# A change to a kernel

A Trainium2 kernel in raw Bass. Each change is traced through the code before it is run; then its result is given, and at the end why.

## The inputs

From the reference program:

~~~python
kernel_name = 'mk_adaln_d1_jaxref_r8_56bee1'
~~~

The reference program's inputs, by name, type and shape:

~~~text
L0_attn_x: float32 [1, 2048, 256]
L0_attn_q_w: float32 [256, 256]
L0_attn_k_w: float32 [256, 256]
L0_attn_v_w: float32 [256, 256]
L0_attn_g_w: float32 [256, 256]
L0_attn_out_w: float32 [256, 256]
L0_attn_fc1_w: float32 [256, 1024]
L0_attn_fc1_b: float32 [1024]
L0_attn_fc2_w: float32 [1024, 256]
L0_attn_fc2_b: float32 [256]
L0_attn_retn_norm_w: float32 [256]
L0_attn_final_norm_w: float32 [256]
L0_ffn_gate_w: float32 [16, 256]
L0_ffn_expert_gate_up: float32 [16, 352, 256]
L0_ffn_expert_down: float32 [16, 256, 176]
L0_ffn_shared_gate_up: float32 [1408, 256]
L0_ffn_shared_down: float32 [256, 704]
L0_ffn_shared_gate_vec: float32 [1, 256]
L0_c: float32 [1, 256]
L0_wmod: float32 [256, 1536]
~~~

## The kernel

This version passes the check below. Parts that the changes do not touch are left out, as marked.

~~~python
from contextlib import ExitStack
import numpy as np
import concourse.bass as bass
from concourse import mybir
F32 = mybir.dt.float32
F32R = mybir.dt.float32r
ALU = mybir.AluOpType
ACT = mybir.ActivationFunctionType
AX = mybir.AxisListType
P = 128
N = 2048
E = 256
KB = E // P
NT = N // P
# ... lines 15 to 20 left out
NX = 16
NR = NX + 1
TOPK = 4
I = 176
IT = I - P
GU = 2 * I
# ... lines 27 to 29 left out
ROW = E + 4
SPARE = N * TOPK
G = 512
NG = N // G
TPG = G // P
EPS = 1e-5
TINY = float(np.finfo(np.float32).tiny)
# ... lines 37 to 71 left out
def build(nc, io, out):
    ctx = ExitStack()
    dram = {n: nc.dram_tensor(n, shape, F32, kind="Internal").ap() for n, shape in (
        ("dispatched", (ETILES * P, ROW)), ("results", (N * TOPK + 4 * P, E)), ("x3_rows", (N, E)), ("x4_rows", (N, E)))}
    with ctx:
# ... lines 77 to 89 left out
        def wait(eng, s, value):
            if isinstance(value, int) and value <= 0:
                return
            eng.wait_ge(s, value)
# ... lines 94 to 102 left out
        with ExitStack() as routed:
            with ExitStack() as attended:
# ... lines 105 to 114 left out
                rows = sb("rows", [P, NT, ROW], side="right")
# ... lines 116 to 118 left out
                logits = sb("logits", [P, NT, NR], side="right")
                order = sb("order", [P, NT, NX], side="right")
                chosen = sb("chosen", [P, NT, NX], side="right")
                before_tile = sb("before_tile", [P, NT + 1, NX], side="right")
                ebefore = sb("ebefore", [P, NX, NX], side="right")
# ... lines 124 to 130 left out
            shared_and_dispatch(nc, io, scopes, sb, sem, wait, alone, bank, gb, weights, tile_expert, h3T, rows, logits,
                                order, chosen, before_tile, ebefore, wsg, wgu, dram, s_filled, s_down)
            release_sems()
        experts_and_combine(nc, io, scopes, sb, sem, wait, alone, bank, ident, gb, weights, tile_expert, wgu, rows, dram, s_down, out)
def setup_and_attention(nc, io, scopes, sb, sem, wait, alone, bank, ident, neghalf, eps, modb, gb, h_all, x2T, wf1, wf2):
    with ExitStack() as local:
# ... lines 137 to 181 left out
        on, osq, og = sb("on", [P, H, DH]), sb("osq", [P, H, DH]), sb("og", [P, H, DH])
# ... lines 183 to 191 left out
        S = {n: sem("s_" + n) for n in names}
# ... lines 193 to 229 left out
        def _(act):
            for dst, name in TABLES:
                src = io[name]
                act.dma_start(dst[tuple([slice(None)] * len(dst.shape))], src).then_inc(S["tables"], 16)
# ... lines 234 to 240 left out
            for k, cols, scale in QKVG:
                nc.scalar.activation(wq[0][:, k, cols], wq32[:, k, cols], ACT.Identity, scale=scale[:, k:k + 1]).then_inc(S["wq_hi"], 1)
# ... lines 243 to 275 left out
            def evacuate_q(t, p):
                wait(act, S["sc_ps"], per(4, t - 1))
                for b in range(2):
                    act.wait_ge(S["qT_ps"], per(2, t) - 1 + b)
                    for half in range(2):
                        rows = slice(64 * half, 64 * half + 64)
                        nc.scalar.copy(qbd[rows, 4 * b:4 * b + 4, P * half:P * half + P],
                                       b_s[b][rows, :].rearrange("p (j s) -> p j s", s=P)).then_inc(S["q_ev"], 1)
# ... lines 284 to 303 left out
            def split_x2T(t, p):
                act.wait_ge(S["x2T_ps"], per(1, t))
                nc.scalar.copy(x2T[0][:, :, bass.ds(t * P, P)], b_hT[:, 0:E].rearrange("p (k s) -> p k s", s=P)).then_inc(S["x2_hi"], 1)
# ... lines 307 to 323 left out
        def _(pool):
# ... lines 325 to 332 left out
            for p in range(2):
                nc.gpsimd.tensor_copy(vs[:, p, :, DH:DH + 1], vdecay[:, :].unsqueeze(2)).then_inc(S["prep"], 1)
# ... lines 335 to 337 left out
            def rms_scale(src, ready, tmp, tmp_name, dst, dst_name, t, p, reader):
                pool.wait_ge(S[ready], per(1, t))
                nc.gpsimd.tensor_tensor(tmp, src, eps[:, 0:tmp.shape[1]], ALU.add).then_inc(S[tmp_name], 1)
# ... lines 341 to 346 left out
            def modulate(t, p):
                pool.wait_ge(S["xn"], per(1, t))
                wait(pool, S["h"], per(1, t - 1))
                nc.gpsimd.tensor_tensor(hm[:, :], xn[:, p, :], modb[:, 1, :], ALU.mult).then_inc(S["hm"], 1)
                pool.wait_ge(S["hm"], per(1, t))
                nc.gpsimd.tensor_tensor(h_all[:, t, :], hm[:, :], modb[:, 0, :], ALU.add).then_inc(S["h"], 1)
            def rms_h(t, p):
                rms_scale(ssq[:, p, :], "ssq", mse[:, p, :], "mse", rms[:, p, :], "rms", t, p, "hr")
            def rope_add(t, p):
                pool.wait_ge(S["rope"], per(3, t))
                wait(pool, S["st_ps"], per(1, t - 2))
                nc.gpsimd.tensor_tensor(qk[:, p, :, :], rot1[:, :, :], rot2[:, :, :], ALU.add).then_inc(S["qk"], 1)
            def decay_q(t, p):
                pool.wait_ge(S["qk"], per(1, t))
                wait(pool, S["qsT_ps"], per(1, t - 1))
                nc.gpsimd.tensor_tensor(qs[:, :].rearrange("p (h d) -> p h d", d=DH), qk[:, p, 0:H, :],
                                        qdecay[:, :].unsqueeze(2).broadcast_to([P, H, DH]), ALU.mult).then_inc(S["qs"], 1)
            def decay_v(t, p):
                pool.wait_ge(S["v"], per(1, t))
                wait(pool, S["st_ps"], per(1, t - 2))
                nc.gpsimd.tensor_tensor(vs[:, p, :, 0:DH], vpad[:, p, :, 0:DH],
                                        vdecay[:, :].unsqueeze(2).broadcast_to([P, H, DH]), ALU.mult).then_inc(S["vs"], 1)
            def decay_state(t, p):
                wait(pool, S["state"], per(1, t - 1))
                nc.gpsimd.tensor_tensor(state_old[:, :, :], state[:, :, 0:DH + 1], sdecay[:, :, :], ALU.mult).then_inc(S["st_old"], 1)
            def gate_o(t, p):
# ... lines 373 to 375 left out
                nc.gpsimd.tensor_tensor(og[:, :, :], on[:, :, :], sg[:, p, :].rearrange("p (h d) -> p h d", d=DH), ALU.mult).then_inc(S["og"], 1)
            def rms_o(t, p):
                pool.wait_ge(S["oms"], per(1, t))
                nc.gpsimd.tensor_tensor(omse[:, :], oms[:, :], eps[:, :], ALU.add).then_inc(S["omse"], 1)
# ... lines 380 to 382 left out
            def scale_o(t, p):
# ... lines 384 to 386 left out
                nc.gpsimd.tensor_tensor(y[:, p, :].rearrange("p (h d) -> p h d", d=DH), og[:, :, :],
                                        orms[:, :].unsqueeze(2).broadcast_to([P, H, DH]), ALU.mult).then_inc(S["y"], 1)
# ... lines 389 to 407 left out
        def _(dve):
# ... lines 409 to 414 left out
            nc.vector.tensor_scalar(rwk[:, :], rw[:, :], float(DH) ** -0.5, None, ALU.mult).then_inc(S["rwk"], 1)
# ... lines 416 to 424 left out
            nc.vector.tensor_scalar(modb[:, 4, :], modb[:, 4, :], 1.0, None, ALU.add).then_inc(S["gates"], 1)
            for n, (k, cols, scale) in enumerate(QKVG):
                dve.wait_ge(S["wq_hi"], n + 1)
                nc.vector.scalar_tensor_tensor(wq[1][:, k, cols], wq32[:, k, cols], scale[:, k:k + 1], wq[0][:, k, cols].bitcast(F32),
                                               ALU.mult, ALU.subtract).then_inc(S["wq_lo"], 1)
            dve.wait_ge(S["tables"], ALL_TABLES)
            dve.wait_ge(S["prep"], PREP)
            def low_weights(t):
                if t == 0:
                    dve.wait_ge(S["wo_hi"], 1)
                    nc.vector.tensor_tensor(wo[1][:, :, :], wo32[:, :, :], wo[0][:, :, :].bitcast(F32), ALU.subtract).then_inc(S["wo_lo"], 1)
                if t == 1:
                    dve.wait_ge(S["w2_in"], 16)
                    dve.wait_ge(S["gates"], 1)
                    nc.vector.tensor_tensor(w2_32, w2_32, modb[:, 2, :].unsqueeze(1).broadcast_to([P, FB, E]), ALU.mult).then_inc(S["w2_ga"], 1)
                    dve.wait_ge(S["w2_hi"], 1)
                    nc.vector.tensor_tensor(wf2[1][:, :, :], w2_32, wf2[0][:, :, :].bitcast(F32), ALU.subtract).then_inc(S["w2_lo"], 1)
                if t == 2:
                    dve.wait_ge(S["decay_in"], 16)
                if t == 3:
                    for k in range(KB):
                        dve.wait_ge(S["w1_hi"], k + 1)
                        nc.vector.scalar_tensor_tensor(wf1[1][:, k, :], w1_32[:, k, :], fw[:, k:k + 1], wf1[0][:, k, :].bitcast(F32),
                                                       ALU.mult, ALU.subtract).then_inc(S["w1_lo"], 1)
            def stats(t, p):
# ... lines 450 to 456 left out
                nc.vector.tensor_scalar(ve[:, p, :], mv[:, p, 1:2], EPS, None, ALU.add).then_inc(S["ve"], 1)
            def normalise(t, p):
                dve.wait_ge(S["rstd"], per(1, t))
                wait(dve, S["hm"], per(1, t - 2))
                nc.vector.tensor_scalar(xn[:, p, :], xt[:, p, :], mv[:, p, 0:1], rstd[:, p, :], ALU.subtract, ALU.mult).then_inc(S["xn"], 1)
            def scale_h(t, p):
                dve.wait_ge(S["rms"], per(1, t))
                wait(dve, S["hT_ps"], per(1, t - 2))
                nc.vector.tensor_scalar(hr[:, p, :], h_all[:, t, :], rms[:, p, :], None, ALU.mult).then_inc(S["hr"], 1)
            def split_hT(t, p):
                dve.wait_ge(S["hT_hi"], per(1, t))
                wait(dve, S["vg_ps"], per(1, t - 2))
                nc.vector.tensor_tensor(hT[1][:, p, :, :].rearrange("p k s -> p (k s)"), b_hT[:, 0:E],
                                        hT[0][:, p, :, :].bitcast(F32).rearrange("p k s -> p (k s)"), ALU.subtract).then_inc(S["hT_lo"], 1)
            def rope(t, p):
# ... lines 472 to 476 left out
                nc.vector.tensor_tensor(rot1[:, :, :], heads, cos[:, t, :].unsqueeze(1).broadcast_to([P, 2 * H, DH]), ALU.mult).then_inc(S["rope"], 1)
                sn = sin[:, t, :].rearrange("p (d two) -> p d two", two=2)
                for e in range(2):
                    nc.vector.tensor_tensor(r2[:, :, :, e], odd_even[:, :, :, 1 - e],
                                            sn[:, :, e].unsqueeze(1).broadcast_to([P, 2 * H, DH // 2]), ALU.mult).then_inc(S["rope"], 1)
            def split_qk(t, p):
                for n in range(2):
                    dve.wait_ge(S["qk_hi"], per(2, t) - 1 + n)
                    nc.vector.tensor_tensor(LO[n], twice(qk[:, p, n * H:n * H + H, :]), HI[n].bitcast(F32), ALU.subtract).then_inc(S["qk_lo"], 1)
# ... lines 486 to 490 left out
            def mask(t, p):
                wait(dve, S["o_ps"], per(1, t - 1))
                for b in range(4):
                    dve.wait_ge(S["sc_ps"], per(4, t) - 3 + b)
                    nc.vector.tensor_tensor(probs[:, 4 * b:4 * b + 4, :], b_s[b][:, :].rearrange("p (h s) -> p h s", s=P),
                                            decay[:, 4 * b:4 * b + 4, :], ALU.mult).then_inc(S["probs"], 1)
            def update_state(t, p):
                dve.wait_ge(S["st_ps"], per(1, t))
                nc.vector.tensor_tensor(state_new[:, :, :], b_vg[:, 0:H * (DH + 1)].rearrange("p (h d) -> p h d", d=DH + 1),
                                        smask[:, :, :], ALU.mult).then_inc(S["st_new"], 1)
# ... lines 501 to 503 left out
                nc.vector.tensor_tensor(state[:, :, 0:DH + 1], state_new[:, :, :], state_old[:, :, :], ALU.add).then_inc(S["state"], 1)
            def normalise_o(t, p):
                dve.wait_ge(S["oTT_ps"], per(1, t))
                o = b_hT[:, :].rearrange("p (h d) -> p h d", d=STRIP)
                nc.vector.tensor_reduce(rabs[:, :], o[:, :, DH:DH + 1], AX.X, ALU.max, apply_absolute_value=True).then_inc(S["rabs"], 1)
# ... lines 509 to 515 left out
                nc.vector.tensor_tensor(on[:, :, :], o[:, :, 0:DH], rden[:, :].unsqueeze(2).broadcast_to([P, H, DH]), ALU.mult).then_inc(S["on"], 1)
            def mean_square_o(t, p):
                dve.wait_ge(S["osq"], per(1, t))
                wait(dve, S["omse"], per(1, t - 1))
                nc.vector.tensor_reduce(oms[:, :], osq[:, :, :], AX.X, ALU.add).then_inc(S["oms"], 1)
            def split_yT(t, p):
                dve.wait_ge(S["yT_hi"], per(1, t))
                wait(dve, S["out_ps"], per(1, t - 1))
                nc.vector.tensor_tensor(yT[1][:, :, :].rearrange("p k s -> p (k s)"), b_vg[:, 0:E],
                                        yT[0][:, :, :].bitcast(F32).rearrange("p k s -> p (k s)"), ALU.subtract).then_inc(S["yT_lo"], 1)
            def residual(t, p):
                dve.wait_ge(S["out_ps"], per(1, t))
                nc.vector.tensor_tensor(h_all[:, t, :], b_qk[:, 0:E], h_all[:, t, :], ALU.add).then_inc(S["x2"], 1)
            def scale_x2(t, p):
                dve.wait_ge(S["rms2"], per(1, t))
                wait(dve, S["x2T_ps"], per(1, t - 2))
                nc.vector.tensor_scalar(x2r[:, p, :], h_all[:, t, :], rms2[:, p, :], None, ALU.mult).then_inc(S["x2r"], 1)
            def split_x2T(t, p):
                dve.wait_ge(S["x2_hi"], per(1, t))
                cols = bass.ds(t * P, P)
                nc.vector.tensor_tensor(x2T[1][:, :, cols], b_hT[:, 0:E].rearrange("p (k s) -> p k s", s=P),
                                        x2T[0][:, :, cols].bitcast(F32), ALU.subtract).then_inc(S["x2_lo"], 1)
# ... lines 538 to 558 left out
        def _(pe):
# ... lines 560 to 596 left out
            def transpose_qk(t, p):
                wait(pe, S["probs"], per(4, t - 1))
                for n, done in enumerate(("qT_ps", "kT_ps")):
                    pe.wait_ge(S["qk_lo"], per(2, t) - 1 + n)
                    for j in range(PAIRS):
                        src = qk2[:, n * H + 2 * j:n * H + 2 * j + 2, :, :].bitcast(F32).rearrange("p h part d -> p (h part d)")
                        tr = nc.tensor.transpose(b_s[2 * n + j // 4][:, (j % 4) * P:(j % 4) * P + P], src, ident[:, :])
                        if j % 4 == 3:
                            tr.then_inc(S[done], 1)
# ... lines 606 to 685 left out
def mlp(nc, io, scopes, sb, sem, wait, alone, bank, ident, neghalf, eps, modb, h_all, x2T, wf1, wf2, h3T,
        rows, logits, order, chosen, before_tile, ebefore, wsg, dram, s_filled):
    with ExitStack() as local:
# ... lines 689 to 698 left out
        versus = early[:, TPG * E:(TPG + 2) * E].rearrange("p (t e x) -> p t e x", t=2, x=NX)
        stage = early[:, 0:2 * KB * GU].rearrange("p (c k n) -> p c k n", c=2, k=KB)
# ... lines 701 to 704 left out
        names = """st_in0 st_in1 w_hi w_lo zeros spare_in fill gab xb b2in wr_in x_in0 x_in1 x_in2 x_in3 res1 res2 res f_ps act a_hi a_lo fc2 x3
            st6 mv ve rstd xn hm h3 tr_ps h32 hi lo lg_ps lg versus ahead order chosen start before
            x3_out row_out0 row_out1 row_out2 row_out3 tab_in""".split()
        S = {n: sem("m_" + n) for n in names}
# ... lines 709 to 716 left out
        def chunk(n):
            cols = slice(n * GU, n * GU + GU)
            return stage[:, n % 2, :, :], [w[:, :, cols] for w in wsg]
# ... lines 720 to 725 left out
        def _(sp):
# ... lines 727 to 732 left out
            def store(t, i):
# ... lines 734 to 736 left out
                sp.dma_start(rows[:, t, 0:E], h3[:, i, :]).then_inc(S[f"row_out{i}"], 16)
            sp.dma_start(ebefore[:, :, :], io["t_before"]).then_inc(S["tab_in"], 16)
            sp.dma_start(spare[:, :], io["t_spare"]).then_inc(S["spare_in"], 16)
            x3_tiles = dram["x3_rows"].rearrange("(t p) e -> t p e", p=P)
            for i in range(TPG):
                load_x(0, i)
            unused = dram["dispatched"].rearrange("(m r p) c -> m p r c", r=4, p=P)
# ... lines 744 to 753 left out
            def body(g, first):
                fill_rows(g)
                if not first:
# ... lines 757 to 768 left out
        def _(pool):
# ... lines 770 to 772 left out
            nc.gpsimd.tensor_copy(fill[:, :, E:E + 1].bitcast(mybir.dt.int32), spare[:, :].unsqueeze(2)).then_inc(S["fill"], 1)
            pool.wait_ge(S["b2in"], 32)
            def gate_x2(g, i):
                t = g * TPG + i
                wait(pool, S["x3"], per(1, t - TPG))
                nc.gpsimd.tensor_tensor(res[:, i, :], h_all[:, t, :], modb[:, 2, :], ALU.mult).then_inc(S["res1"], 1)
            def residual(g, i):
# ... lines 780 to 782 left out
                nc.gpsimd.tensor_tensor(res[:, i, :], res[:, i, :], xt[:, i, :], ALU.add).then_inc(S["res"], 1)
            def add_bias(g, i):
                pool.wait_ge(S[f"x_in{i}"], g * 16 + 16)
                nc.gpsimd.tensor_tensor(xt[:, i, :], xt[:, i, :], b2[:, :], ALU.add).then_inc(S["xb"], 1)
# ... lines 787 to 790 left out
            def modulate(g, i):
                t, p = g * TPG + i, i % 2
                pool.wait_ge(S["xn"], per(1, t))
                nc.gpsimd.tensor_tensor(xn[:, p, :], xn[:, p, :], modb[:, 4, :], ALU.mult).then_inc(S["hm"], 1)
# ... lines 795 to 797 left out
                nc.gpsimd.tensor_tensor(h3[:, i, :], xn[:, p, :], modb[:, 3, :], ALU.add).then_inc(S["h3"], 1)
            nc.gpsimd.tensor_tensor(b2[:, :], b2[:, :], modb[:, 2, :], ALU.mult).then_inc(S["gab"], 1)
            pool.wait_ge(S["gab"], 1)
            def body(g, first):
                for i in range(TPG):
                    add_bias(g, i)
                if not first:
# ... lines 805 to 818 left out
        def _(act):
# ... lines 820 to 828 left out
            def evacuate(g, i):
# ... lines 830 to 835 left out
                nc.scalar.copy(h3T[0][:, :, bass.ds(t * P, P)], hT32[:, p, :, :]).then_inc(S["hi"], 1)
            def body(g, first):
                for b in range(FB):
                    gelu(g, b)
                    if first and b < SCH:
# ... lines 841 to 843 left out
                    if not first and b >= TAIL:
# ... lines 845 to 849 left out
        def _(dve):
            nc.vector.memset(before_tile[:, 0, :], 0.0).then_inc(S["start"], 1)
            dve.wait_ge(S["start"], 1)
            dve.wait_ge(S["tab_in"], 16)
            def split(g, b):
                n = g * FB + b
                dve.wait_ge(S["a_hi"], n + 1)
                nc.vector.tensor_tensor(a1[1][:, b % RING, :], act1[:, b % 2, :], a1[0][:, b % RING, :].bitcast(F32), ALU.subtract).then_inc(S["a_lo"], 1)
            def add_residual(g, i):
# ... lines 859 to 861 left out
                nc.vector.tensor_tensor(h_all[:, t, :], outs[i // 2][:, (i % 2) * E:(i % 2) * E + E], res[:, i, :], ALU.add).then_inc(S["x3"], 1)
            def stats(g, i):
# ... lines 864 to 871 left out
                nc.vector.tensor_scalar(ve[:, p, :], mv[:, p, 1:2], EPS, None, ALU.add).then_inc(S["ve"], 1)
            def normalise(g, i):
# ... lines 874 to 876 left out
                nc.vector.tensor_scalar(xn[:, p, :], h_all[:, t, :], mv[:, p, 0:1], rstd[:, p, :], ALU.subtract, ALU.mult).then_inc(S["xn"], 1)
            def low_part(g, i):
                t, p = g * TPG + i, i % 2
                dve.wait_ge(S["hi"], per(1, t))
                cols = bass.ds(t * P, P)
                nc.vector.tensor_tensor(h3T[1][:, :, cols], hT32[:, p, :, :], h3T[0][:, :, cols].bitcast(F32), ALU.subtract).then_inc(S["lo"], 1)
            def keep_logits(g, i):
                t = g * TPG + i
                dve.wait_ge(S["lg_ps"], per(1, t))
                nc.vector.tensor_copy(logits[:, t, :], b_lg[:, 0:NR]).then_inc(S["lg"], 1)
            def compare(g, h):
                t, u = g * TPG + 2 * h, g * 2 + h
                two = bass.ds(t, 2)
                dve.wait_ge(S["lg"], t + 2)
                nc.vector.tensor_tensor(versus[:, :, :, :], logits[:, two, 0:NX].unsqueeze(2).broadcast_to([P, 2, NX, NX]),
                                        logits[:, two, 0:NX].unsqueeze(3).broadcast_to([P, 2, NX, NX]), ALU.subtract).then_inc(S["versus"], 1)
                dve.wait_ge(S["versus"], u + 1)
                nc.vector.scalar_tensor_tensor(versus[:, :, :, :], ebefore[:, :, :].unsqueeze(1).broadcast_to([P, 2, NX, NX]), -TINY,
                                               versus[:, :, :, :], ALU.mult, ALU.is_lt).then_inc(S["ahead"], 1)
            def choose(g, h):
                t, u = g * TPG + 2 * h, g * 2 + h
                two = bass.ds(t, 2)
                dve.wait_ge(S["ahead"], u + 1)
                nc.vector.tensor_reduce(order[:, two, :], versus[:, :, :, :], AX.X, ALU.add).then_inc(S["order"], 1)
                dve.wait_ge(S["order"], u + 1)
                nc.vector.tensor_scalar(chosen[:, two, :], order[:, two, :], TOPK - 0.5, None, ALU.is_lt).then_inc(S["chosen"], 1)
                dve.wait_ge(S["chosen"], u + 1)
                for n in range(2):
                    wait(dve, S["before"], t + n)
                    nc.vector.tensor_tensor(before_tile[:, bass.ds(t + n + 1, 1), :], before_tile[:, bass.ds(t + n, 1), :],
                                            chosen[:, bass.ds(t + n, 1), :], ALU.add).then_inc(S["before"], 1)
# ... lines 908 to 912 left out
            def body(g, first):
                for b in range(FB):
                    if first and 0 < b <= SCH:
                        st, dst = chunk(b - 1)
                        dve.wait_ge(S["w_hi"], b)
                        nc.vector.tensor_tensor(dst[1], st, dst[0].bitcast(F32), ALU.subtract).then_inc(S["w_lo"], 1)
                    if not first and b == SKEW:
# ... lines 920 to 922 left out
                    if not first and b >= SKEW and b <= SKEW + TPG:
                        finish(g - 1, b - SKEW)
                    if not first and b >= TAIL:
                        low_part(g - 1, b - TAIL)
                    if not first and b > TAIL:
                        keep_logits(g - 1, b - TAIL - 1)
                    if not first and b == FB - 2:
                        compare(g - 1, 0)
                    if not first and b == FB - 1:
                        choose(g - 1, 0)
                    if b == 0 and not (isinstance(g, int) and g < 2):
                        keep_logits(g - 2, TPG - 1)
                        compare(g - 2, 1)
                    if b == 1 and not (isinstance(g, int) and g < 2):
                        choose(g - 2, 1)
# ... lines 938 to 940 left out
            for i in range(TPG + 1):
# ... lines 942 to 945 left out
                if i == 2:
                    choose(NG - 2, 1)
# ... lines 948 to 951 left out
        def _(pe):
            pe.wait_ge(S["wr_in"], 16)
            def first_product(g, b):
                n = g * FB + b
                wait(pe, S["act"], n - 3)
                cols = bass.ds(g * G, G)
                for k in range(KB):
                    m = slice(b * P, b * P + P)
                    for i, (wn, xn_) in enumerate(((0, 0), (0, 1), (1, 0))):
                        mm = nc.tensor.matmul(hidden[b % RING][:, :], wf1[wn][:, k, m], x2T[xn_][:, k, cols],
                                              start=(k == 0 and i == 0), stop=(k == KB - 1 and i == 2))
                mm.then_inc(S["f_ps"], 1)
            def second_product(g, b):
# ... lines 965 to 968 left out
                for i in range(TPG):
                    dst = outs[i // 2][:, (i % 2) * E:(i % 2) * E + E]
                    cols = slice(i * P, i * P + P)
                    for j, (an, wn) in enumerate(((0, 0), (0, 1), (1, 0))):
                        mm = nc.tensor.matmul(dst, a1[an][:, b % RING, cols], wf2[wn][:, b, :],
# ... lines 974 to 989 left out
            def body(g, first):
                for b in range(FB):
# ... lines 992 to 994 left out
                    elif not first:
                        second_product(g - 1, FB - SKEW + b)
                    if b == 0 and not (isinstance(g, int) and g < 2):
                        route(g - 2, TPG - 1)
                    if not first and b > TAIL:
                        route(g - 1, b - TAIL - 1)
                    if not first and b >= TAIL:
# ... lines 1002 to 1009 left out
        scopes.pop()
def shared_and_dispatch(nc, io, scopes, sb, sem, wait, alone, bank, gb, weights, tile_expert, h3T, rows, logits,
                        order, chosen, before_tile, ebefore, wsg, wgu, dram, s_filled, s_down):
    INT = mybir.dt.int32
    NB = len(SBLOCKS)
    RING, SKEW = 3, 2
    with ExitStack() as local:
        scopes.append(local)
        wsd = [sb(f"wsd_{n}", [P, NB, E], F32R) for n in ("hi", "lo")]
        stage = sb("stage", [P, 2, KB, GU])
        hid = sb("hid", [P, 2, G])
        a1 = [sb(f"s_a1_{n}", [P, RING, G], F32R) for n in ("hi", "lo")]
# ... lines 1022 to 1028 stand in the diff
        pick, slot = sb("pick", [P, NT, NX]), sb("slot", [P, TOPK, NT], INT)
        slot_e, slot32, cmp_, ez = ebefore, weights, pick, chosen
        used, base, end = sb("used", [P, NX]), sb("base", [P, NX]), sb("end", [P, NX])
        base_row = sb("base_row", [P, NX])
        ecount = sb("ecount", [1, ETILES])
        wsum, wrec = sb("wsum", [P, NT]), sb("wrec", [P, NT])
        names = """tab_in ones st_in0 st_in1 w_hi w_lo z_ps g_ps u_ps act hid a_hi a_lo fc2 x_in0 x_in1 x_in2 x_in3 sh x4 x4_out0 x4_out1 x4_out2 x4_out3
            chain ez exps rank_ps count_ps slots pad col tiles""".split()
        S = {n: sem("r_" + n) for n in names}
        s_sent = [sem(f"r_sent{t}") for t in range(NT)]
        block = local.enter_context(nc.Block())
        gate_b, up_b, b_rank, b_count = bank[0:2], bank[2:4], bank[6], bank[7]
        outs = [bank[4:6], bank[6:8]]
        NCHUNKS = 3
        x3_tiles = dram["x3_rows"].rearrange("(t p) e -> t p e", p=P)
        x4_tiles = dram["x4_rows"].rearrange("(t p) e -> t p e", p=P)
# ... lines 1045 to 1060 left out
        def _(sp):
            for dst, name in ((later, "t_later"), (steps, "t_steps"), (tile_no, "t_tiles"), (dest, "t_dest")):
                sp.dma_start(dst[tuple([slice(None)] * len(dst.shape))], io[name]).then_inc(S["tab_in"], 16)
# ... lines 1064 to 1069 left out
                wait(sp, S["w_lo"], NCHUNKS + e - 1)
                p = (NCHUNKS + i) % 2
                sp.dma_start(stage[:, p, :, :], experts_gu[e, :, :, :]).then_inc(S[f"st_in{p}"], 16)
            def load_x3(g, i):
                wait(sp, S[f"x4_out{i}"], g * 16)
                sp.dma_start(x4[:, i, :], x3_tiles[g * TPG + i, :, :]).then_inc(S[f"x_in{i}"], 16)
            def store_x4(g, i):
                sp.wait_ge(S["x4"], g * TPG + i + 1)
                sp.dma_start(x4_tiles[g * TPG + i, :, :], x4[:, i, :]).then_inc(S[f"x4_out{i}"], 16)
            def body(g, q):
                first = isinstance(g, int) and g == 0
                for i in range(TPG):
                    if not first and i == 2:
# ... lines 1083 to 1088 stand in the diff
            for t in range(NT):
                sp.wait_ge(s_sent[t], 16 * TOPK)
            sp.dma_start(rows[:, :, 0:E], io["expert_d"][0:P]).then_inc(s_down, 16)
            for i in range(TPG):
                store_x4(NG - 1, i)
            for i in range(TPG):
                sp.wait_ge(S[f"x4_out{i}"], 16 * NG)
        @block.gpsimd
        def _(pool):
            nc.gpsimd.memset(rows[:, :, E:ROW], 0.0).then_inc(S["pad"], 1)
# ... lines 1099 to 1115 stand in the diff
        def _(act):
            def split(st, dst, n, p):
                act.wait_ge(S[f"st_in{p}"], arrived(n, p))
                nc.scalar.copy(dst[0], st).then_inc(S["w_hi"], 1)
            def exponentials():
                act.wait_ge(S["ez"], 1)
                nc.scalar.activation(ez[:, :, :], ez[:, :, :], ACT.Exp).then_inc(S["exps"], 1)
                nc.scalar.activation(sgate[:, :], logits[:, :, NX], ACT.Exp, scale=-1.0).then_inc(S["exps"], 1)
            def high_down(n):
                _, st, dst = chunk(n)
                split(st, dst, n, n % 2)
            high_down(0)
            high_down(1)
# ... lines 1129 to 1136 left out
            def body(g, q):
                for b in range(NB):
                    hidden(g, b)
                    if isinstance(g, int) and g == 0 and b == 1:
                        high_down(2)
                    if isinstance(g, int) and g == 0 and b == NB - 1:
# ... lines 1143 to 1145 left out
                        st, dst = expert_chunk(g * TPG + b - 1, p)
                        split(st, dst, NCHUNKS + g * TPG + b - 1, p)
            groups(nc.scalar, body)
        @block.vector
        def _(dve):
            def low(st, dst, n):
                dve.wait_ge(S["w_hi"], n + 1)
                nc.vector.tensor_tensor(dst[1], st, dst[0].bitcast(F32), ALU.subtract).then_inc(S["w_lo"], 1)
            done = [0]
            def chain(ins):
                done[0] += 1
                ins.then_inc(S["chain"], 1)
# ... lines 1158 to 1170 stand in the diff
                chain(nc.vector.tensor_copy(used[:, :], b_count[:, 0:NX]))
                chain(nc.vector.tensor_tensor(cmp_[:, :, :], used[:, :].unsqueeze(2).broadcast_to([P, NX, NX]),
                                              steps[:, :].unsqueeze(1).broadcast_to([P, NX, NX]), ALU.is_gt))
                chain(nc.vector.tensor_reduce(used[:, :], cmp_[:, :, :], AX.X, ALU.add))
                chain(nc.vector.tensor_tensor(cmp_[:, :, :], used[:, :].unsqueeze(1).broadcast_to([P, NX, NX]), ebefore[:, :, :], ALU.mult))
                chain(nc.vector.tensor_reduce(base[:, :], cmp_[:, :, :], AX.X, ALU.add))
                chain(nc.vector.tensor_scalar(base_row[:, :], base[:, :], float(P), None, ALU.mult))
                dve.wait_ge(S["rank_ps"], 1)
                chain(nc.vector.tensor_tensor(slot_e[:, :, :], b_rank[:, 0:NT * NX].rearrange("p (t e) -> p t e", e=NX),
                                              base_row[:, :].unsqueeze(1).broadcast_to([P, NT, NX]), ALU.add))
            def slots(k):
                chain(nc.vector.scalar_tensor_tensor(flat(pick), flat(order), float(k), flat(slot_e), ALU.is_equal, ALU.mult))
                chain(nc.vector.tensor_reduce(slot32[:, k, :], pick[:, :, :], AX.X, ALU.add))
                nc.vector.tensor_copy(slot[:, k, :], slot32[:, k, :]).then_inc(S["slots"], 1)
            def less_best():
                chain(nc.vector.tensor_reduce(best[:, :], logits[:, :, 0:NX], AX.X, ALU.max))
                nc.vector.tensor_tensor(ez[:, :, :], logits[:, :, 0:NX], best[:, :].unsqueeze(2).broadcast_to([P, NT, NX]), ALU.subtract).then_inc(S["ez"], 1)
            def experts_of_tiles(part):
                if part == 0:
                    chain(nc.vector.tensor_tensor(end[:, :], base[:, :], used[:, :], ALU.add))
                    chain(nc.vector.tensor_scalar(ecount[:, :], tile_no[0:1, :], end[0:1, 0:1], None, ALU.is_ge))
                for e in range(max(1, part * NX // 4), (part + 1) * NX // 4):
                    chain(nc.vector.scalar_tensor_tensor(ecount[:, :], tile_no[0:1, :], end[0:1, e:e + 1], ecount[:, :], ALU.is_ge, ALU.add))
                if part == 3:
                    nc.vector.tensor_scalar(tile_expert[0:1, :], ecount[:, :], NX - 1.0, None, ALU.min).then_inc(S["tiles"], 1)
            def shared_gate():
                dve.wait_ge(S["exps"], 2)
                chain(nc.vector.tensor_scalar(sgate[:, :], sgate[:, :], 1.0, None, ALU.add))
                chain(nc.vector.reciprocal(sgate[:, :], sgate[:, :]))
            def weigh(k):
                chain(nc.vector.scalar_tensor_tensor(flat(pick), flat(order), float(k), flat(ez), ALU.is_equal, ALU.mult))
                chain(nc.vector.tensor_reduce(weights[:, k, :], pick[:, :, :], AX.X, ALU.add))
            def share():
                chain(nc.vector.tensor_reduce(wsum[:, :], weights[:, :, :].rearrange("p k t -> p t k"), AX.X, ALU.add))
                chain(nc.vector.reciprocal(wrec[:, :], wsum[:, :]))
                chain(nc.vector.tensor_tensor(weights[:, :, :], weights[:, :, :], wrec[:, :].unsqueeze(1).broadcast_to([P, TOPK, NT]), ALU.mult))
# ... lines 1207 to 1215 stand in the diff
                dve.wait_ge(S["u_ps"], n + 1)
                nc.vector.tensor_tensor(hid[0:m, b % 2, :], hid[0:m, b % 2, :], up_b[b % 2][0:m, :], ALU.mult).then_inc(S["hid"], 1)
                dve.wait_ge(S["a_hi"], n + 1)
                wait(dve, S["fc2"], n - 2)
                nc.vector.tensor_tensor(a1[1][0:m, b % RING, :], hid[0:m, b % 2, :], a1[0][0:m, b % RING, :].bitcast(F32), ALU.subtract).then_inc(S["a_lo"], 1)
            def add_shared(g, i, q):
                t, p = g * TPG + i, i % 2
                dve.wait_ge(S["fc2"], per(NB, g))
                wait(dve, S["x4"], per(1, t - 2))
                nc.vector.scalar_tensor_tensor(sh[:, p, :], outs[q][i // 2][:, (i % 2) * E:(i % 2) * E + E], sgate[:, bass.ds(t, 1)],
                                               gb[:, :], ALU.mult, ALU.mult).then_inc(S["sh"], 1)
                dve.wait_ge(S["sh"], per(1, t))
                dve.wait_ge(S[f"x_in{i}"], g * 16 + 16)
# ... lines 1229 to 1242 stand in the diff
                    shared_gate()
                elif g == 1 and b < 5:
                    experts_of_tiles(b - 1)
                    weigh(b - 1)
                elif g == 1:
                    share()
            def body(g, q):
                for b in range(NB):
# ... lines 1251 to 1258 stand in the diff
                    if 1 <= b <= TPG:
                        st, dst = expert_chunk(g * TPG + b - 1, (NCHUNKS + b - 1) % 2)
                        low(st, dst, NCHUNKS + g * TPG + b - 1)
            groups(nc.vector, body)
            for i in range(TPG):
                add_shared(NG - 1, i, (NG - 1) % 2)
        @block.tensor
        def _(pe):
# ... lines 1267 to 1273 stand in the diff
            def first_product(g, b):
                n = g * NB + b
                start, m = SBLOCKS[b]
                cols = bass.ds(g * G, G)
                for part, dst, done, free in ((0, gate_b, "g_ps", "act"), (SI, up_b, "u_ps", "hid")):
                    wait(pe, S[free], n - 1)
                    for k in range(KB):
                        for i, (wn, xn_) in enumerate(((0, 0), (0, 1), (1, 0))):
                            mm = nc.tensor.matmul(dst[b % 2][0:m, :], wsg[wn][:, k, part + start:part + start + m], h3T[xn_][:, k, cols],
                                                  start=(k == 0 and i == 0), stop=(k == KB - 1 and i == 2))
                    mm.then_inc(S[done], 1)
            def second_product(g, b, q):
                n, m = g * NB + b, SBLOCKS[b][1]
                if isinstance(g, int) and g == 0:
                    pe.wait_ge(S["w_lo"], b // 2 + 1)
                pe.wait_ge(S["a_lo"], n + 1)
                if b == 0:
                    wait(pe, S["sh"], (g - 1) * TPG)
                    if isinstance(g, int) and g == 1:
                        pe.wait_ge(S["slots"], 1)
                for i in range(TPG):
                    dst = outs[q][i // 2][:, (i % 2) * E:(i % 2) * E + E]
                    for j, (an, wn) in enumerate(((0, 0), (0, 1), (1, 0))):
                        mm = nc.tensor.matmul(dst, a1[an][0:m, b % RING, i * P:i * P + P], wsd[wn][0:m, b, :],
                                              start=(b == 0 and j == 0 and i % 2 == 0), stop=(b == NB - 1 and j == 2), skip_group_check=True)
                mm.then_inc(S["fc2"], 1)
# ... lines 1300 to 1306 stand in the diff
                    elif not (isinstance(g, int) and g == 0):
                        second_product(g - 1, NB - SKEW + b, 1 - q)
            groups(nc.tensor, body)
            for b in range(NB - SKEW, NB):
                second_product(NG - 1, b, (NG - 1) % 2)
        scopes.pop()
def experts_and_combine(nc, io, scopes, sb, sem, wait, alone, bank, ident, gb, weights, tile_expert, wgu, rows, dram, s_down, out):
    INT = mybir.dt.int32
    XR, YR = 16, 4
    TROWS = P // 2
    with ExitStack() as local:
        scopes.append(local)
        wda = [sb(f"wda_{n}", [P, NX, E], F32R) for n in ("hi", "lo")]
        wdt = sb("wdt", [P, NX, E], F32R)
        stage = sb("d_stage", [P, 2, 4, E])
# ... lines 1322 to 1328 left out
        S = {n: sem("e_" + n) for n in names}
        s_in = [sem(f"e_in{r}") for r in range(XR)]
        s_sent = [sem(f"e_sent{r}") for r in range(YR)]
        s_ys = [sem(f"c_ys{t}") for t in range(NT)]
        s_sum = [sem(f"c_sum{k}") for k in range(TOPK)]
        s_out = sem("c_out")
        flat = [w[:, :, :, :].rearrange("p k e n -> p (k e n)").bitcast(F32) for w in wgu]
        TILES_IN = KB * NX * GU // (TOPK * E)
        ys = [flat[t // TILES_IN][:, (t % TILES_IN) * TOPK * E:(t % TILES_IN + 1) * TOPK * E].rearrange("p (k e) -> p k e", e=E) for t in range(NT)]
        acc = wda[1][:, :, :].bitcast(F32)
        res = dram["results"][0:N * TOPK, :].rearrange("(t p k) e -> t p k e", k=TOPK, p=P)
        out_tiles = out.rearrange("a (t p) e -> (a t) p e", p=P)
        t_bank, gu_bank, hT_bank, y_bank = bank[0:2], bank[2:4], bank[4:6], bank[6:8]
        dispatched = dram["dispatched"].rearrange("(j p) c -> j p c", p=P)
        NCH = 8
        LAG = 4
        def chunk(n):
            e = 4 * (n % 4)
            if n < 4:
                return rows[:, e:e + 4, 0:E], [x[:, e:e + 4, :] for x in wda]
# ... lines 1349 to 1359 left out
        with nc.Block() as block:
            @block.sync
            def _(sp):
# ... lines 1363 to 1371 left out
                def body(j, r, live):
                    if live(0):
                        wait(sp, s_sent[r % YR], sent(j - XR, r))
                        sp.dma_start(xe[:, r, :], dispatched[j, :, :]).then_inc(s_in[r], 16)
                    if isinstance(j, int) and j in (2, 3):
                        load_down(j + 4)
                    if isinstance(j, int) and j == XR - 1:
                        sp.wait_ge(S["w_lo"], 4)
                        sp.dma_start(rows[:, :, 0:E], dram["x4_rows"].rearrange("(t p) e -> p t e", p=P)).then_inc(S["x4_in"], 16)
                pipeline(nc.sync, body)
                for r in range(YR):
                    sp.wait_ge(s_sent[r], 16 * ETILES // YR)
# ... lines 1384 to 1386 left out
            def _(pool):
                nc.gpsimd.memset(stage[:, :, :, :], 0.0).then_inc(S["zero"], 1)
                nc.gpsimd.memset(hx[:, :, :], 0.0).then_inc(S["zero"], 1)
                def send(j, r):
                    pool.wait_ge(S["y"], per(1, j))
                    alone(pool)
                    pool.indirect_dma_start(out=dram["results"], out_offset=bass.IndirectOffsetOnAxis(ap=xe[:, r, E:E + 1].bitcast(INT), axis=0),
                                            in_=yb[:, r % YR, :], in_offset=None).then_inc(s_sent[r % YR], 16)
# ... lines 1395 to 1397 left out
                for r in range(YR):
                    pool.wait_ge(s_sent[r], 16 * ETILES // YR)
            @block.scalar
            def _(act):
# ... lines 1402 to 1420 left out
                def body(j, r, live):
                    if isinstance(j, int) and j < 4:
# ... lines 1423 to 1428 left out
                for t in range(NT):
                    act.wait_ge(s_sum[TOPK - 1], t + 1)
# ... lines 1431 to 1433 left out
            def _(dve):
                def low_w(n):
                    dve.wait_ge(S["w_hi"], n + 1)
                    st, dst = chunk(n)
                    if n < 4:
                        nc.vector.tensor_tensor(dst[1], st, dst[0].bitcast(F32), ALU.subtract).then_inc(S["w_lo"], 1)
                    else:
                        nc.vector.tensor_tensor(dst[1], st[TROWS:P], dst[1].bitcast(F32), ALU.subtract).then_inc(S["w_lo"], 1)
                dve.wait_ge(S["zero"], 2)
                def low_x(j, p):
                    dve.wait_ge(S["x_hi"], per(1, j))
                    nc.vector.tensor_tensor(xT[1][:, p, :, :].rearrange("p k s -> p (k s)"), t_bank[p][:, 0:E],
                                            xT[0][:, p, :, :].bitcast(F32).rearrange("p k s -> p (k s)"), ALU.subtract).then_inc(S["x_lo"], 1)
                def product(j, p):
                    dve.wait_ge(S["sg"], per(1, j))
                    wait(dve, S["hT_ps"], per(1, j - 2))
                    nc.vector.tensor_tensor(hx[:, p, 0:P], sg[:, p, 0:P], gu_bank[p][:, I:I + P], ALU.mult)
                    twice = hx[:, p, P:2 * P].rearrange("p (n c) -> p n c", n=2)[:, :, 0:IT]
                    nc.vector.tensor_tensor(twice, sg[:, p, P:I].unsqueeze(1).broadcast_to([P, 2, IT]),
                                            gu_bank[p][:, I + P:GU].unsqueeze(1).broadcast_to([P, 2, IT]), ALU.mult).then_inc(S["hx"], 1)
                def low_h(j, p, q):
                    dve.wait_ge(S["h_hi"], per(1, j))
                    nc.vector.tensor_tensor(hT[1][:, q, :], hT_bank[p][:, 0:2 * P], hT[0][:, q, :].bitcast(F32), ALU.subtract).then_inc(S["h_lo"], 1)
                def result(j, r):
                    dve.wait_ge(S["y_ps"], per(1, j))
                    wait(dve, s_sent[r % YR], sent(j - YR, r))
                    nc.vector.tensor_tensor(yb[:, r % YR, :], y_bank[r % 2][:, 0:E], gb[:, :], ALU.mult).then_inc(S["y"], 1)
                def body(j, r, live):
                    if isinstance(j, int) and j < 4:
# ... lines 1463 to 1469 left out
                def add(t, k):
# ... lines 1471 to 1474 left out
                    nc.vector.scalar_tensor_tensor(acc[:, t, :], ys[t][:, k, :], weights[:, k, t:t + 1],
                                                   rows[:, t, 0:E] if k == 0 else acc[:, t, :], ALU.mult, ALU.add).then_inc(s_sum[k], 1)
                dve.wait_ge(S["x4_in"], 16)
                for t in range(0, NT, 2):
                    for k in range(TOPK):
                        add(t, k)
                        add(t + 1, k)
            @block.tensor
            def _(pe):
# ... lines 1484 to 1490 left out
                def load_expert(j, r):
                    nc.tensor.reg_load(expert_reg[r], tile_expert[0:1, bass.ds(j, 1)])
                def expert(r):
                    return nc.s_assert_within(nc.tensor.snap(expert_reg[r]), 0, NX - 1, skip_runtime_bounds_check_because="tile_expert is computed as at most NX - 1")
# ... lines 1495 to 1517 left out
                def body(j, r, live):
# ... lines 1519 to 1521 left out
                    if isinstance(j, int) and j == LAG:
# ... lines 1523 to 1548 left out
~~~

## The check

Each version is built for the chip and then run in the instruction-level simulator with its race detector on. The run must end, and the outputs must be finite and agree with the reference within bounds. A version can fail by a data race, a semaphore race, a deadlock, NaN or inf, wrong values, a read of memory that it has not written, or a refusal by the build. The simulator fills memory that was never written with NaN and refuses most reads of bytes that still belong to an earlier tile.

## Change 1, to the kernel above

~~~diff
--- before.py
+++ after.py
@@ -1022,7 +1022,7 @@
         x4, sh = sb("s_x4", [P, TPG, E]), sb("sh", [P, 2, E])
         sgate = sb("sgate", [P, NT])
         later, ones = sh[:, 0, 0:P], sh[:, 0, P:2 * P]
-        versus = sh[:, 1, :].rearrange("p (e x) -> p e x", x=NX)
+        versus = x4[:, :, :].rearrange("p t (e x) -> p t e x", x=NX)
         steps, tile_no = sb("steps", [P, NX]), sb("tile_no", [P, ETILES])
         dest = sb("dest", [P, TOPK, NT], INT)
         best = sb("best", [P, NT])
@@ -1083,6 +1083,8 @@
                         for n in range(TPG):
                             store_x4(g - 1, n)
                     load_expert(g * TPG + i, i)
+                if first:
+                    sp.wait_ge(S["chain"], 3)
                 for i in range(TPG):
                     load_x3(g, i)
             groups(nc.sync, body)
@@ -1099,17 +1101,24 @@
             nc.gpsimd.memset(ones[:, :], 1.0).then_inc(S["ones"], 1)
             pool.wait_ge(S["pad"], 1)
             pool.wait_ge(s_filled, 16 * (ETILES // 4))
+            HALF = NT // 2
+            def number(k, half):
+                for t in range(half * HALF, half * HALF + HALF):
+                    wait(pool, s_sent[t], 16 * k)
+                cols = slice(half * HALF, half * HALF + HALF)
+                nc.gpsimd.tensor_copy(rows[:, cols, E:E + 1].bitcast(INT), dest[:, k, cols].unsqueeze(2)).then_inc(S["col"], 1)
+            pool.wait_ge(S["tab_in"], 64)
+            number(0, 0)
+            number(0, 1)
             for k in range(TOPK):
-                for t in range(NT):
-                    wait(pool, s_sent[t], 16 * k)
-                if k == 0:
-                    pool.wait_ge(S["tab_in"], 64)
-                nc.gpsimd.tensor_copy(rows[:, :, E:E + 1].bitcast(INT), dest[:, k, :].unsqueeze(2)).then_inc(S["col"], 1)
-                pool.wait_ge(S["col"], k + 1)
-                pool.wait_ge(S["slots"], TOPK)
-                for t in range(NT):
-                    pool.indirect_dma_start(out=dram["dispatched"], out_offset=bass.IndirectOffsetOnAxis(ap=slot[:, k, t:t + 1], axis=0),
-                                            in_=rows[:, t, :], in_offset=None).then_inc(s_sent[t], 16)
+                for half in range(2):
+                    if k:
+                        number(k, half)
+                    pool.wait_ge(S["col"], 2 * k + half + 1)
+                    pool.wait_ge(S["slots"], k + 1)
+                    for t in range(half * HALF, half * HALF + HALF):
+                        pool.indirect_dma_start(out=dram["dispatched"], out_offset=bass.IndirectOffsetOnAxis(ap=slot[:, k, t:t + 1], axis=0),
+                                                in_=rows[:, t, :], in_offset=None).then_inc(s_sent[t], 16)
             for t in range(NT):
                 pool.wait_ge(s_sent[t], 16 * TOPK)
         @block.scalar
@@ -1158,13 +1167,17 @@
                 dve.wait_ge(S["chain"], done[0])
             def flat(x):
                 return x[:, :, :].rearrange("p t e -> p (t e)")
-            def choose(t):
-                chain(nc.vector.tensor_tensor(versus[:, :, :], logits[:, t, 0:NX].unsqueeze(1).broadcast_to([P, NX, NX]),
-                                              logits[:, t, 0:NX].unsqueeze(2).broadcast_to([P, NX, NX]), ALU.subtract))
-                chain(nc.vector.scalar_tensor_tensor(versus[:, :, :], ebefore[:, :, :], -TINY, versus[:, :, :], ALU.mult, ALU.is_lt))
-                chain(nc.vector.tensor_reduce(order[:, t, :], versus[:, :, :], AX.X, ALU.add))
-                chain(nc.vector.tensor_scalar(chosen[:, t, :], order[:, t, :], TOPK - 0.5, None, ALU.is_lt))
-                chain(nc.vector.tensor_tensor(before_tile[:, t + 1, :], before_tile[:, t, :], chosen[:, t, :], ALU.add))
+            def choose():
+                last = slice(NT - TPG, NT)
+                chain(nc.vector.tensor_tensor(versus[:, :, :, :], logits[:, last, 0:NX].unsqueeze(2).broadcast_to([P, TPG, NX, NX]),
+                                              logits[:, last, 0:NX].unsqueeze(3).broadcast_to([P, TPG, NX, NX]), ALU.subtract))
+                chain(nc.vector.scalar_tensor_tensor(versus[:, :, :, :], ebefore[:, :, :].unsqueeze(1).broadcast_to([P, TPG, NX, NX]), -TINY,
+                                                     versus[:, :, :, :], ALU.mult, ALU.is_lt))
+                chain(nc.vector.tensor_reduce(order[:, last, :], versus[:, :, :, :], AX.X, ALU.add))
+                chain(nc.vector.tensor_scalar(chosen[:, last, :], order[:, last, :], TOPK - 0.5, None, ALU.is_lt))
+                for t in range(NT - TPG, NT):
+                    chain(nc.vector.tensor_tensor(before_tile[:, t + 1, :], before_tile[:, t, :], chosen[:, t, :], ALU.add))
+                return done[0]
             def bases():
                 dve.wait_ge(S["tab_in"], 64)
                 dve.wait_ge(S["count_ps"], 1)
@@ -1207,9 +1220,7 @@
             def low_down(n):
                 _, st, dst = chunk(n)
                 low(st, dst, n)
-            choose(NT - 4)
-            low_down(0)
-            low_down(1)
+            choose()
             def hidden(g, b):
                 n, m = g * NB + b, SBLOCKS[b][1]
                 dve.wait_ge(S["act"], n + 1)
@@ -1229,14 +1240,17 @@
                 nc.vector.tensor_tensor(x4[:, i, :], sh[:, p, :], x4[:, i, :], ALU.add).then_inc(S["x4"], 1)
             def route(g, b):
                 if g == 0 and b == 0:
-                    choose(NT - 2)
-                    choose(NT - 1)
+                    bases()
+                    slots(0)
+                    low_down(0)
                 elif g == 0 and b == 1:
+                    low_down(1)
+                    slots(1)
+                elif g == 0 and b == 2:
                     low_down(2)
-                    bases()
-                elif g == 0 and b in (2, 3):
-                    slots(2 * b - 4)
-                    slots(2 * b - 3)
+                    slots(2)
+                elif g == 0 and b == 3:
+                    slots(3)
                 elif g == 0 and b == 4:
                     less_best()
                 elif g == 1 and b == 0:
@@ -1251,8 +1265,6 @@
                     if b == SKEW and not (isinstance(g, int) and g == 0):
                         for i in range(TPG):
                             add_shared(g - 1, i, 1 - q)
-                    if isinstance(g, int) and g == 0 and b == 0:
-                        choose(NT - 3)
                     hidden(g, b)
                     if isinstance(g, int):
                         route(g, b)
@@ -1267,7 +1279,7 @@
             def count():
                 pe.wait_ge(S["ones"], 1)
                 pe.wait_ge(S["tab_in"], 64)
-                pe.wait_ge(S["chain"], 5 * TPG)
+                pe.wait_ge(S["chain"], 4 + TPG)
                 nc.tensor.matmul(b_count[:, 0:NX], ones[:, :], before_tile[:, NT, :], start=True, stop=True).then_inc(S["count_ps"], 1)
                 nc.tensor.matmul(b_rank[:, 0:NT * NX], ones[:, :], before_tile[:, 0:NT, :], start=True, stop=False)
                 nc.tensor.matmul(b_rank[:, 0:NT * NX], later[:, :], chosen[:, :, :], start=False, stop=True).then_inc(S["rank_ps"], 1)
@@ -1300,7 +1312,7 @@
             def body(g, q):
                 for b in range(NB):
                     first_product(g, b)
-                    if isinstance(g, int) and g == 0 and b == 2:
+                    if isinstance(g, int) and g == 0 and b == 0:
                         count()
                     if b >= SKEW:
                         second_product(g, b - SKEW, q)
~~~

### Trace

1. Hunks in order.
- 1022: `versus` moves from `sh[:, 1, :]` to all of `x4`, seen as [P, 4, 16, 16].
- 1083: SP, in the first group, waits `S["chain"]` >= 3 before `load_x3`.
- 1099: Pool numbers `rows[:, :, E]` in halves of 8 tiles; `S["col"]` counts to 8; the slots wait becomes `k + 1`.
- 1158: `choose()` handles tiles 12 to 15 at once, touching `versus`, `order`, `chosen`, `before_tile` and `chain`.
- 1207: the opening `low_down(0)`, `low_down(1)` go; only `choose()` remains.
- 1229: `route` at g = 0 is `bases, slots(0), low_down(0)` / `low_down(1), slots(1)` / `low_down(2), slots(2)` / `slots(3)`.
- 1251: `choose(NT - 3)` goes from the DVE body.
- 1267: `count` waits `4 + TPG` = 8 instead of 20.
- 1300: `count()` is called at b = 0 instead of b = 2.

2. `versus` in `x4`: N = 2048 gives NT = 16, and G = 512 gives TPG = 4. `x4` is [P, 4, 256] and 256 = 16 x 16, so the view is exact. The question is whether `sp.dma_start(x4[:, i, :], ...)` can land while `versus` is live. In `choose()` the subtract is chain 1, the compare is chain 2 and the `tensor_reduce` that last reads `versus` is chain 3. SP waits for 3, and an increment attached to the instruction fires on its completion. This closes on `sp.wait_ge(S["chain"], 3)`. No later write through the name `versus` is printed.

3. Shapes and writers in `choose()`: `ebefore[:, :, :].unsqueeze(1).broadcast_to([P, TPG, NX, NX])` has the operand form that mlp used with 2 tiles. `order[:, last, :]` is [P, 4, 16], matching the reduce over X. The adds for t = 12..15 write `before_tile` 13..16 from 12..15. Each goes through `chain`, which ends in `dve.wait_ge(S["chain"], done[0])`. `before_tile[:, 12]` comes from mlp's `choose(NG - 2, 1)`, tiles 10 and 11, in the earlier block. Every source has a writer.

4. Count: 1 + 1 + 1 + 1 + 4 = 8 = `4 + TPG`, so PE starts after the last add. PE reaches `count` after `first_product(0, 0)`, whose `act` and `hid` waits have value -1 and are skipped. DVE does `choose()`, `hidden(0, 0)`, then `bases()`, waiting for `count_ps` and `rank_ps`. PE gives both without needing anything DVE issues after `choose()`. Banks 6 and 7 hold the rank and count. `outs[1]` takes those banks only from g = 1, behind `pe.wait_ge(S["slots"], 1)`. The slots(0) copy follows the read of `b_rank` by chain waits. No cycle and no bank conflict here.

5. `ones` and `later` lie in `sh[:, 0]`. `add_shared` writes `sh` no earlier than g = 1 behind `S["fc2"]` >= NB, and PE issued `count` before those products. Matmuls complete in program order, by the Trainium skill's TensorE page. That closes the overlap.

6. Pool: for k = 0, `number(0, 0)` and `number(0, 1)` give `col` 1 and 2, and the waits are `2 * 0 + 0 + 1` = 1 and 2. At k = 1 they are 3 and 4; at k = 3, 7 and 8. Before overwriting half 0 at k = 1, `wait(pool, s_sent[t], 16 * k)` holds until 16 for tiles 0..7, so the sends of k = 0 have landed. `slots >= k + 1` is raised by the copy into `slot[:, k, :]`. Pool reads only that k. `slot32` and `pick` are private to DVE at this point. Closed.

7. Low parts and `S["w_lo"]`. `low` increments one shared semaphore for both kinds of chunk. The old DVE order was `low_down(0)`, `low_down(1)`, then at b = 1 `low_down(2)` inside `route`, then expert 0 in the body: values 1, 2, 3, 4. The new order is:
- b = 0: `low_down(0)` gives 1.
- b = 1: `route` runs `low_down(1)`, giving 2; then the body's `if 1 <= b <= TPG` runs `low(st, dst, NCHUNKS + 0)` for expert 0, giving 3.
- b = 2: `route` runs `low_down(2)`, giving 4; then expert 1 gives 5.
So value 3 no longer means that chunk 2 is finished.

8. Who relies on value 3? SP's expert load says `wait(sp, S["w_lo"], NCHUNKS + e - 1)`, then `p = (NCHUNKS + i) % 2` and a DMA into `stage[:, p, :, :]`.
- e = 0: waits for 2, half 1. Half 1 held chunk 1, and 2 includes `low_down(1)`. Safe.
- e = 1: waits for 3, half 4 % 2 = 0. Half 0 holds chunk 2, since `high_down(n)` calls `split(st, dst, n, n % 2)` and waits on `st_in0` for n = 2.
`chunk` itself is among the left-out lines, but the `n % 2` pairing with `st_in` gives the stage half.

9. Does anything else hold expert 1's load until `low_down(2)` has read half 0? The read is `nc.vector.tensor_tensor(dst[1], st, dst[0].bitcast(F32), ALU.subtract)`, issued after `hidden(0, 2)`. `hidden(0, 2)` waits for PE's third gate/up products and for ACT. SP's load follows the wait for 3 directly, and 3 is raised at the end of DVE's b = 1. The start of `load_expert` is partly left out; the printed wait is the one just before the DMA. An extra `w_hi` wait there would show only that the high copy was done, not the DVE read. No printed line orders DMA and read.

10. Can value 3 arise at all, or does DVE stall at expert 0? Its `low` waits `w_hi` >= 4. ACT runs `high_down(0)`, `high_down(1)`, and at b = 1 `high_down(2)` and then expert 0's split, giving `w_hi` 4. Expert 0's load needs `w_lo` 2, which DVE supplies earlier in b = 1, after `hidden(0, 1)`, whose ACT work precedes `high_down(2)`. There is no cycle, so value 3 is reached on every run.

11. Consequence: SP writes `stage[:, 0]` with expert 1's gate/up weights while DVE has yet to read chunk 2 of the shared down weights there. Read and DMA write are unordered. If the DMA lands first, `wsd` low gets expert 1's numbers minus chunk 2's high part, a gross error.

12. PE's `S["w_lo"] >= b // 2 + 1` with b = 4 is 3, also met by expert 0's increment. There `a_lo` >= 5 comes from DVE's `hidden(0, 4)`, behind `low_down(2)` in DVE's queue and after several of its chain waits. That read is in practice held back, so step 8 is the first fault.

13. Weighing: `versus` over `x4`, the chain counts, the halves on Pool and the early `count` all close. The reordering of `low_down(2)` behind expert 0's low part breaks the meaning of `w_lo` = 3 for SP's load of expert 1 into stage half 0. It holds on every schedule, in the first group. The forecast is a data race in SBUF; wrong values would follow if no detector stopped the run.

Verdict before the run: it fails with a data race (chance of passing: 4 in 100).

### Result

The version failed with a data race.

~~~text
RaceCondition: Single-core race (core 0)
READ(stage) without proper synchronization with prior op WRITE(stage) that updates r_st_in0 to 48, but this READ only waited on r_st_in0 >= 32 since its last clear or decrement (20 increments before that are not counted). The prior op is SDMA packets on HWDGE queue of SP (qSPDynamicHW) engines 0,1,2,3,4,5,6,7,8,9,10,11,12,13,14,15 (#113 on engine 0).
Prior Instruction I-4578 :  SP DMACopy wait:S[r_w_lo]>=3 out=[dt.float32@stage_set:[[1408, 128], [352, 2], [1, 352]]] in=[dt.float32@expert_gu_set+352:[[5632, 128], [720896, 2], [1, 352]]] queue=qSPDynamicHW mode=Copy oob_is_err=True cce_op=AluOpType.bypass single_packet=False ant_dge_precooked=True  update:S[r_st_in0]+=16
Current Instruction I-5239 : DVE TensorTensor wait:S[r_w_hi]>=3 out=[dt.float32r@wsd_lo_set+1024:[[1536, 96], [1, 512]]] in=[dt.float32@stage_set:[[1408, 96], [352, 2], [1, 256]], dt.float32@wsd_hi_set+1024:[[1536, 96], [1, 512]]] op=AluOpType.subtract  update:S[r_w_lo]++1
~~~

## Trying a fix

Steps 7 to 9 found it. Expert 1's load (`r_w_lo` >= 3, raising `r_st_in0` to 48) overwrites `stage` half 0 while `low_down(2)` reads it, having waited only to 32 through `r_w_hi` >= 3. A repair must finish `low_down(2)` before expert 0's low part, as increment 3.

~~~diff
--- before.py
+++ after.py
@@ -1247,6 +1247,6 @@
                     low_down(1)
                     slots(1)
+                    low_down(2)
                 elif g == 0 and b == 2:
-                    low_down(2)
                     slots(2)
                 elif g == 0 and b == 3:
~~~

Chunks 0, 1 and 2 now raise `w_lo` to 1, 2 and 3, and expert 0 raises it to 4, so the wait of every expert load counts the last reader of its half, and PE's wait for 3 means chunk 2. `low_down(2)` needs `w_hi` 3, which ACT gives after its own `hidden(0, 1)` and before expert 0's split, so no cycle appears. The left-out load of chunk 2 and a fault hidden elsewhere are the remaining risks. Chance of passing: 90 in 100.

The patched version passed the check.

The check found no race in the patched version, and the other hunks pass together; none was tested alone, and the patched version was not run on a chip. It cures the fault: value 3 again counts `low_down(2)`, with no wait added. It gives up the part of the change that put `low_down(2)` at b = 2. PE's wait for 3 at b = 4 is mended by the same move. The word "must" before the diff was too strong: keeping `low_down(2)` at b = 2 and making expert 1's load wait for 4 would also order that load after the read (not run), though PE's wait for 3 would still not count `low_down(2)`.

## Why change 1 failed

The deciding rule comes from the code: a wait on a shared counter proves only the work whose increments make up the value, and whatever is ordered before that work. Before the change, `route` ran `low_down(2)` at b = 1, ahead of expert 0's low part in the DVE body. The order of the queue alone gave value 3 its meaning; the printed waits on `w_lo` are the same in both. A chip would be exposed too: the DMA runs on SDMA engines that nothing printed orders against the VectorE read (not run).

The trace in hindsight. The forecast was right, and steps 7 to 9 decided it; they hold. Step 8 rested in part on `chunk`, whose body is left out, and step 9 on left-out lines of `load_expert`; the message settles both for this pair, with `stage` as the tensor, `r_w_lo>=3` as the DMA's wait and `r_st_in0` as its semaphore. The closings of steps 2 to 6 (`versus` in `x4`, the counts of 8, Pool's halves, early `count`) agree with the pass of the patched version, which keeps those edits. Step 12's weakened PE wait at b = 4 is restored there too, since 3 again includes chunk 2.

To carry over. When work is moved past another increment of the semaphore that it raises, list the increments in their new order and recheck what each waited value now proves, above all for the DMA that reuses the buffer.
